# A change to a kernel

A Trainium2 kernel in raw Bass. Each change is traced through the code before it is run; then its result is given, and at the end why.

## The inputs

The reference program's inputs, by name, type and shape:

~~~text
x: float32 [8, 512, 256]
cond_1024: float32 [8, 256]
L0_cond_router_W: float32 [512, 8]
L0_cond_router_bias: float32 [8]
L0_cond_w1: float32 [256, 512]
L0_cond_w3: float32 [256, 512]
L0_cond_w2: float32 [512, 256]
L0_cond_W1e: float32 [8, 256, 256]
L0_cond_W2e: float32 [8, 256, 256]
L1_cond_Wxz: float32 [256, 256]
L1_cond_bxz: float32 [256]
L1_cond_Whz: float32 [256, 256]
L1_cond_bhz: float32 [256]
L1_cond_Wxr: float32 [256, 256]
L1_cond_bxr: float32 [256]
L1_cond_Whr: float32 [256, 256]
L1_cond_bhr: float32 [256]
L1_cond_Wxh: float32 [256, 256]
L1_cond_bxh: float32 [256]
L1_cond_Whh: float32 [256, 256]
L1_cond_bhh: float32 [256]
L1_cond_Whq: float32 [256, 256]
L1_cond_bhq: float32 [256]
~~~

## The kernel

This version passes the check below. Parts that the changes do not touch are left out, as marked.

~~~python
import concourse.bass as bass
from concourse import mybir
from contextlib import ExitStack
def moe_then_gru(nc, x, cond, router_w, router_b, w1, w3, w2, we1, we2,
                 wxz, bxz, whz, bhz, wxr, bxr, whr, bhr, wxh, bxh, whh, bhh, whq, bhq, out):
    F32 = mybir.dt.float32
    F32R = mybir.dt.float32r
    ALU = mybir.AluOpType
    ACT = mybir.ActivationFunctionType
    AX = mybir.AxisListType
    B, T, C = x.shape
    P = 128
    TS = P // B
    NT = T // TS
    KC = C // P
    HS = w1.shape[1]
    NE = we1.shape[0]
    HE = we1.shape[2]
    NSH = HS // P
    NUP = NSH + NE
    NDN = 1 + NE
    NG = 4
    GW = C // NG
    Q = 32
    NI = GW // Q
    GATES = 3
    RW = GATES * GW
    PAIR = 2 * P
# ... lines 29 to 31 left out
    HALF = TS // 2
    ctx = ExitStack()
    with ctx:
        def sb(name, shape, dtype=F32):
            return ctx.enter_context(nc.sbuf_tensor(name, shape, dtype))
        def sem(name):
            return ctx.enter_context(nc.semaphore(name))
        x_all = sb("x_all", [P, NT, C])
        xT_all = sb("xT_all", [P, NT, KC, P])
# ... lines 41 to 47 stand in the diff
        w1_high = sb("w1_high", [P, KC, HS], F32R)
        w3_high = sb("w3_high", [P, KC, HS], F32R)
        w2_sb = sb("w2_sb", [P, NSH, C])
        we1_low = sb("we1_low", [P, NE, KC, HE], F32R)
        we1_high = sb("we1_high", [P, NE, KC, HE], F32R)
        gru_raw = sb("gru_raw", [P, 11, KC, C])
        raw = [gru_raw[:, r, :, :] for r in range(7)]
        ordered = {r: gru_raw[:, 7 + i, :, :] for i, r in enumerate((1, 3, 5, 6))}
        we2_sb = sb("we2_sb", [P, NE, HE // P, C])
        wxT = sb("wxT", [P, KC, NG, RW])
        whT = sb("whT", [P, GATES, NI, C])
# ... lines 59 to 61 left out
        ident = sb("ident", [P, P])
        zeros = sb("zeros", [P, P])
        rank = sb("rank", [P, NE])
        logits = sb("logits", [P, NT, NE])
# ... lines 66 to 71 left out
        gates_all = sb("gates_all", [P, NT, NE])
        best = sb("best", [P, NT])
        den = sb("den", [P, NT])
        rden = sb("rden", [P, NT])
        okay = sb("okay", [P, NT])
        hid = sb("hid", [P, NSH, PAIR])
        hid_e = sb("hid_e", [P, HRING, HE // P, PAIR])
        x_high = sb("x_high", [P, 2, 2, KC, P], F32R)
        x_low = sb("x_low", [P, 2, 2, KC, P], F32R)
        x1T = sb("x1T", [P, 2, KC, P])
        late_x = x_all[:, NT // 2:, :].rearrange("p n c -> p (n c)")
# ... lines 83 to 88 stand in the diff
        xs = spent[:, 0:TS * RW].rearrange("p (t c) -> p t c", t=TS)
        spent = spent[:, TS * RW:]
        later_sig = spent[:, 0:NSH * PAIR].rearrange("p (u t) -> p u t", u=NSH)
        spent = spent[:, NSH * PAIR:]
        xproj = spent[:, 0:NG * RW].rearrange("p (j c) -> p j c", j=NG)
        y_bias, y_out = (spent[:, NG * RW + i * C:NG * RW + (i + 1) * C] for i in range(2))
        yst = spent[:, NG * RW + 2 * C:NG * RW + 3 * C].rearrange("p (i t) -> p i t", i=NI)
        h0_rows = sb("h0_rows", [P, NI, Q])
        t_r = sb("t_r", [P, NI, Q])
        t_z = sb("t_z", [P, NI, Q])
        a_row = sb("a_row", [P, NI, Q])
        t_h = sb("t_h", [P, NI, Q])
        t_rT = sb("t_rT", [P, NI, Q])
        rhT = sb("rhT", [P, NI, B])
        h0T = sb("h0T", [P, NI, Q])
        factors = sb("factors", [P, NI, Q, 2])
        terms = sb("terms", [P, NI, Q, 2])
        hist = sb("hist", [P, TS, NI, B, 2])
        r_bank = ctx.enter_context(nc.psum_tensor("r_bank", [P, 512], F32))
        zc_bank = ctx.enter_context(nc.psum_tensor("zc_bank", [P, 512], F32))
        up_ps = [ctx.enter_context(nc.psum_tensor(f"up_ps{i}", [P, 512], F32)) for i in range(2)]
        dn_ps = [ctx.enter_context(nc.psum_tensor(f"dn_ps{i}", [P, 512], F32)) for i in range(2)]
# ... lines 111 to 117 stand in the diff
        ld_h0 = sem("ld_h0")
        ld_gru = sem("ld_gru")
        ld_bias = sem("ld_bias")
# ... lines 121 to 125 left out
        ident_ready = sem("ident_ready")
        consts_ready = sem("consts_ready")
        ordered_done = sem("ordered_done")
# ... lines 129 to 138 stand in the diff
        score_ready = sem("score_ready")
        gates_ready = sem("gates_ready")
        dve_setup = sem("dve_setup")
        bias_ready = sem("bias_ready")
# ... lines 143 to 148 left out
        acc_done = sem("acc_done")
# ... lines 150 to 152 left out
        xp_ready = sem("xp_ready")
# ... lines 154 to 164 left out
        x_high_ready = sem("x_high_ready")
# ... lines 166 to 179 left out
        y_done = sem("y_done")
        kept_busy = sem("kept_busy")
# ... lines 182 to 200 stand in the diff
        gate_bh = [bhr, bhz, bhh]
        LDR, LDG = 16 * 3, 16 * 7
# ... lines 203 to 209 stand in the diff
            src = tr_ps[m % 2]
            if kind == "x":
                return xT_all[:, 2 * i:2 * i + 2, :, :].rearrange("p n k t -> p (n k t)"), src[:, 0:512], 1.0
            if kind == "cond":
                return condT[:, :, :].rearrange("p k t -> p (k t)"), src[:, 0:C], 1.0
            _, part, gate = WEIGHTS[i]
            s = WSCALE[part][gate]
            if part == "x":
                return wxT[:, :, :, COLS[gate]], src[:, 0:KC * C].rearrange("p (k j n) -> p k j n", k=KC, j=NG), s
            if part == "h":
                return whT[:, gate, :, :].rearrange("p k c -> p (k c)"), src[:, 0:KC * C], s
# ... lines 221 to 227 stand in the diff
        SPAN = 2 * TS
        FIRST_STEP = 5
        NPAIR = NT // 2
# ... lines 231 to 233 left out
        for r in range(SPAN):
            begin = COUNT1 * r + sum(c for at, c in COUNT2.items() if at < r)
            GAP1.append(range(begin, begin + COUNT1))
            UP_GAP2.append(range(begin + COUNT1, begin + COUNT1 + COUNT2.get(r, 0)))
        assert UP_GAP2[-1].stop == len(UNITS) * UP_MM
# ... lines 239 to 249 left out
        GAP2 = [SLOTS[2 * r:2 * r + 2] for r in range(SPAN)]
        assert len(SLOTS) == 2 * SPAN
# ... lines 252 to 257 left out
            ADD2[15 + 2 * g + (g >= NE - 2)] = (g, 0)
            ADD2[16 + 2 * g + (g >= NE - 2)] = (g, 1)
# ... lines 260 to 265 stand in the diff
            sp = s + TS * ((n + 1) % 2)
            return (n + 1) // 2 + (sp >= FIRST_STEP), (sp - FIRST_STEP) % SPAN
        def stages(n):
            return 0 <= n < NT, 0 <= n + 1 < NT, 0 <= n - 1 < NT
        def xp_bank(q):
            return aux if q == 1 else misc
        def x1_bank(t):
            return misc if t % 2 == 0 else aux
        def iterations(body):
            for n in range(NT + 1):
# ... lines 276 to 278 left out
        def _(sp):
            def load_x(i, tiles):
                for n in range(tiles.start, tiles.stop):
                    sp.dma_start(x_all[:, n, :], x[:, n * TS:(n + 1) * TS, :]).then_inc(ld_x[i], 16)
            def load_gru(r):
                sp.dma_start(raw[r][:, :, :], gru_w[r].rearrange("(o p) c -> p o c", p=P)).then_inc(ld_gru, 16)
            load_x(0, slice(0, 2))
            sp.dma_start(w1_raw, w1.rearrange("(k p) h -> p k h", p=P)).then_inc(ld_w13, 16)
            sp.dma_start(w3_raw, w3.rearrange("(k p) h -> p k h", p=P)).then_inc(ld_w13, 16)
            load_x(1, slice(2, EARLY))
            sp.dma_start(rw_sb[:, :, :], router_w.rearrange("(k p) e -> p k e", p=P)).then_inc(ld_router, 16)
            sp.dma_start(cond_tok[:, :], cond.rearrange("b (a c) -> b a c", a=1).to_broadcast([B, TS, C])).then_inc(ld_router, 16)
            sp.dma_start(rbias[:, :], router_b.rearrange("(a e) -> a e", a=1).to_broadcast([P, NE])).then_inc(ld_router, 16)
            sp.dma_start(we1_raw, we1.rearrange("e (k p) h -> p e k h", p=P)).then_inc(ld_we1, 16)
            sp.wait_ge(consts_ready, 1)
            for j in range(NG):
                sp.dma_start(h0_rows[Q * j:Q * j + B, :, :], cond[:, GW * j:GW * (j + 1)].rearrange("b (i q) -> b i q", i=NI)).then_inc(ld_h0, 16)
            for r, _, _ in WEIGHTS:
                load_gru(r)
            sp.dma_start(w2_sb[:, :, :], w2.rearrange("(k p) c -> p k c", p=P)).then_inc(ld_w2, 16)
            sp.dma_start(we2_sb[:, :, :, :], we2.rearrange("e (k p) c -> p e k c", p=P)).then_inc(ld_we2, 16)
            for gate in range(GATES):
                for dst, src in ((bias_rows, gate_bx[gate]), (bias_h, gate_bh[gate])):
                    sp.dma_start(dst[:, :, COLS[gate]], src.rearrange("(a j n) -> a j n", a=1, j=NG)
                                 .to_broadcast([P, NG, GW])).then_inc(ld_bias, 16)
            sp.dma_start(bias_q[:, :], bhq.rearrange("(a c) -> a c", a=1).to_broadcast([P, C])).then_inc(ld_bias, 16)
            load_x(2, slice(EARLY, LATE_X))
# ... lines 306 to 311 stand in the diff
                    sp.dma_start(xs[Q * j:Q * j + B, half * HALF:(half + 1) * HALF, :], src).then_inc(done, 16)
            sp.wait_ge(xp_ready, GATES)
            sp.dma_start(by_token, xproj[:, :, :]).then_inc(xp_stored, 16)
            sp.wait_ge(xp_stored, 16)
            sp.wait_ge(xs_zeroed, 1)
            gate_rows(0, xs_first)
            gate_rows(1, xs_second)
            def body(n, scan, proj, outs):
                if proj:
                    t = n + 1
                    sp.wait_ge(xp_ready, GATES * (t + 1))
                    sp.wait_ge(xs_second, 16 * NG * t)
                    sp.dma_start(by_token, xproj[:, :, :]).then_inc(xp_stored, 16)
                    sp.wait_ge(xp_stored, 16 * (t + 1))
                    sp.wait_ge(seeded_zc, TS * n + HALF)
                    gate_rows(0, xs_first)
                if outs:
                    sp.wait_ge(y_ready, n)
                    sp.dma_start(out[:, (n - 1) * TS:n * TS, :], y_out[:, :]).then_inc(out_stored, 16)
# ... lines 331 to 336 stand in the diff
        def _(pool):
            pool.memset(h0_rows[:, :, :], 0.0).then_inc(ident0, 1)
            pool.memset(ident[:, :], 0.0).then_inc(ident0, 1)
            pool.wait_ge(ident0, 2)
            pool.affine_select(out=ident[:, :], in_=ident[:, :], compare_op=ALU.not_equal, fill=1.0, base=0,
# ... lines 342 to 349 left out
            for r, w in ordered.items():
                for o in range(KC):
                    pool.tensor_copy(w[:, o, :].rearrange("p (i j c) -> p i j c", i=NI, j=NG),
                                     raw[r][:, o, :].rearrange("p (j i c) -> p i j c", j=NG, i=NI)).then_inc(ordered_done, 1)
            pool.wait_ge(tr_done, WEIGHTS_DONE)
            pool.memset(xs, 0.0).then_inc(xs_zeroed, 1)
# ... lines 356 to 363 stand in the diff
            def take_round(e):
                for m in in_round(e):
                    if m % 2 == 0:
                        take(m)
            def score_tanh(i, tiles):
                act.wait_ge(logits_ready, i + 1)
                act.activation(score[:, tiles, :], logits[:, tiles, :], ACT.Tanh, scale=0.5).then_inc(score_ready, 1)
            def consume_up(p, place):
                u, ps = UNITS[place], up_ps[place % 2]
                act.wait_ge(up_done, len(UNITS) * p + place + 1)
                if u < 0:
                    act.activation(sig(p)[:, ~u, :], ps[:, 0:PAIR], ACT.Tanh, scale=0.5).then_inc(sig_done, 1)
                else:
                    if u >= HRING:
                        act.wait_ge(dn_done, turn(2 * p + 1, u - HRING + 1) + 1)
                    elif p > 0:
                        act.wait_ge(dn_done, turn(2 * p - 1, (u - NE) % HRING + NE - HRING + 1) + 1)
                    act.activation(hid_e[:, u % HRING, :, :].rearrange("p k t -> p (k t)"), ps[:, 0:2 * PAIR], ACT.Gelu)\
                       .then_inc(gelu_ready, 1)
            def split_x(p):
                if p > 1:
                    act.wait_ge(up_done, len(UNITS) * (p - 1))
                elif p == 0:
                    act.wait_ge(tr_act, 1)
# ... lines 388 to 394 stand in the diff
                    act.activation(high[:, :, :], raw_w, ACT.Copy).then_inc(w13_high_ready, 1)
            def split_we1(e):
                act.wait_ge(ld_we1, 16)
                act.activation(we1_high[:, e, :, :], we1_raw[:, e, :, :], ACT.Copy).then_inc(we1_high_ready, 1)
            def seed_r(n, s):
                if (n, s) == (0, 0):
                    act.wait_ge(bits_set, 2)
                else:
                    act.wait_ge(tr_ready, NI * (TS * n + s))
                act.activation(r_ps, xs[:, s, 0:GW], ACT.Copy).then_inc(seeded_r, 1)
            def seed_zc(n, s):
                if (n, s) == (0, 0):
                    act.wait_ge(bits_set, 2)
                else:
                    act.wait_ge(th_ready, NI * (TS * n + s))
                act.activation(zc_bank[:, 0:2 * GW], xs[:, s, GW:RW], ACT.Copy).then_inc(seeded_zc, 1)
            def keep_states(t):
                act.wait_ge(hT_ready, NI * (TS * (t + 1) + 1))
                if t > 0:
                    act.wait_ge(y_done, t)
                act.activation(yst[:, :, :].rearrange("p i (b t) -> p i b t", b=B),
                               hist[:, :, :, :, 1].rearrange("p t i b -> p i b t"), ACT.Copy).then_inc(yst_ready, 1)
            def copy_x1T(t):
                act.wait_ge(x1T_done, t + 1)
                act.activation(x1T[:, t % 2, :, :].rearrange("p k t -> p (k t)"), x1_bank(t)[:, 0:C], ACT.Copy).then_inc(x1T_ready, 1)
# ... lines 420 to 428 left out
            for e in range(1, NE):
                split_we1(e)
                if e == 2:
                    score_tanh(0, slice(0, EARLY))
            for e in range(NE):
                consume_up(0, NSH + e)
                take_round(e)
                if e == NE - 2:
                    split_x(1)
            copy_x1T(0)
# ... lines 439 to 448 stand in the diff
            def body(n, scan, proj, outs):
                for s in range(TS):
                    p, r = place_of(n, s)
                    last = s + 1 == TS
                    after = (n, s + 1) if scan and not last else (n + 1, 0) if proj and last else None
                    if scan:
                        for i in range(NI):
                            if i == 0:
                                act.wait_ge(r_done, TS * n + s + 1)
                            act.activation(t_r[:, i, :], r_ps[:, i * Q:(i + 1) * Q], ACT.Tanh, scale=0.5).then_inc(tr_ready, 1)
                        act.wait_ge(z_done, TS * n + s + 1)
                        act.activation(t_z[:, :, :].rearrange("p i q -> p (i q)"), z_ps, ACT.Tanh, scale=0.5).then_inc(tz_ready, 1)
                    if after:
                        if s + 1 == HALF:
                            act.wait_ge(xs_second, 16 * NG * (n + 1))
                        if last:
                            act.wait_ge(xs_first, 16 * NG * (n + 2))
                        seed_r(*after)
                    if scan:
                        act.wait_ge(tz_ready, TS * n + s + 1)
# ... lines 469 to 476 stand in the diff
                                act.wait_ge(c_done, TS * n + s + 1)
                            act.activation(t_h[:, i, :], c_ps[:, i * Q:(i + 1) * Q], ACT.Tanh, scale=-1.0).then_inc(th_ready, 1)
# ... lines 479 to 489 left out
        def _(dve):
            chain = [0]
            def link(ins):
# ... lines 493 to 499 stand in the diff
                return a.rearrange("p (n a) -> p n a", a=1).to_broadcast([P, a.shape[-1], NE])
            def take(m):
                dve.wait_ge(tr_done, m + 1)
                dst, src, s = evacuate(m)
                dve.tensor_scalar(dst, src, s, None, ALU.mult).then_inc(tr_dve, 1)
            def take_round(e):
                for m in in_round(e):
                    if m % 2 == 1:
# ... lines 508 to 518 stand in the diff
            def find_best(tiles):
                return [lambda: link(dve.tensor_reduce(best[:, tiles], sel[:, tiles, :], AX.X, ALU.max)),
                        lambda: link(dve.tensor_tensor(hit[:, tiles, :], sel[:, tiles, :], over_experts(best[:, tiles]), ALU.is_equal)),
                        lambda: link(dve.tensor_tensor(hit[:, tiles, :], hit[:, tiles, :], over_tiles(rank[:, :], tiles), ALU.mult)),
                        lambda: link(dve.tensor_reduce(best[:, tiles], hit[:, tiles, :], AX.X, ALU.max)),
                        lambda: link(dve.tensor_tensor(first[:, tiles, :], hit[:, tiles, :], over_experts(best[:, tiles]), ALU.is_equal))]
            def route(tiles):
                def no_first():
                    link(dve.scalar_tensor_tensor(sel[:, tiles, :], first[:, tiles, :], -1e30, sel[:, tiles, :], ALU.mult, ALU.add))
                def shares():
                    link(dve.scalar_tensor_tensor(rden[:, tiles], rden[:, tiles], SHARE, okay[:, tiles], ALU.mult, ALU.mult))
                def gates():
                    dve.tensor_tensor(gates_all[:, tiles, :], score[:, tiles, :], mask[:, tiles, :], ALU.add).then_inc(gates_ready, 1)
                return [lambda: score_tiles(tiles), lambda: select(tiles), *find_best(tiles),
                        lambda: link(dve.tensor_copy(mask[:, tiles, :], first[:, tiles, :])), no_first, *find_best(tiles),
                        lambda: link(dve.tensor_tensor(mask[:, tiles, :], mask[:, tiles, :], first[:, tiles, :], ALU.add)),
                        lambda: link(dve.tensor_tensor(score[:, tiles, :], score[:, tiles, :], mask[:, tiles, :], ALU.mult)),
                        lambda: link(dve.tensor_reduce(den[:, tiles], score[:, tiles, :], AX.X, ALU.add)),
                        lambda: link(dve.tensor_scalar(okay[:, tiles], den[:, tiles], 1e-9, None, ALU.is_gt)),
                        lambda: link(dve.tensor_scalar(rden[:, tiles], den[:, tiles], 1e-9, None, ALU.add)),
                        lambda: link(dve.reciprocal(rden[:, tiles], rden[:, tiles])), shares,
                        lambda: link(dve.tensor_scalar(okay[:, tiles], okay[:, tiles], -SHARE / TOP_K, SHARE / TOP_K, ALU.mult, ALU.add)),
                        lambda: link(dve.tensor_tensor(score[:, tiles, :], score[:, tiles, :], over_experts(rden[:, tiles]), ALU.mult)),
                        lambda: link(dve.tensor_tensor(mask[:, tiles, :], mask[:, tiles, :], over_experts(okay[:, tiles]), ALU.mult)), gates]
            def gate_biases():
                dve.wait_ge(ld_bias, LDB)
                for gate in range(GATES):
                    dve.tensor_tensor(bias_rows[:, :, COLS[gate]], bias_rows[:, :, COLS[gate]], bias_h[:, :, COLS[gate]], ALU.add).then_inc(bias_ready, 1)
            def shared_silu(p, u):
                dve.wait_ge(sig_done, NSH * p + u + 1)
                dve.scalar_tensor_tensor(sig(p)[:, u, :], sig(p)[:, u, :], 1.0, up_ps[u % 2][:, 0:PAIR], ALU.add, ALU.mult)\
                   .then_inc(silu_done, 1)
            def shared_hidden(p, u):
                dve.wait_ge(silu_done, NSH * p + u + 1)
                dve.tensor_tensor(hid[:, u, :], sig(p)[:, u, :], up_ps[u % 2][:, PAIR:2 * PAIR], ALU.mult).then_inc(shared_ready, 1)
            def split_x(p):
                dve.wait_ge(x_high_ready, p + 1)
# ... lines 556 to 562 stand in the diff
                for i, (low, raw_w, high) in enumerate(((w1_low, w1_raw, w1_high), (w3_low, w3_raw, w3_high))):
                    dve.wait_ge(w13_high_ready, i + 1)
                    dve.tensor_tensor(low[:, :, :], raw_w, high[:, :, :].bitcast(F32), ALU.subtract).then_inc(w13_split, 1)
            def split_we1(e):
                dve.wait_ge(we1_high_ready, e + 1)
                dve.tensor_tensor(we1_low[:, e, :, :], we1_raw[:, e, :, :], we1_high[:, e, :, :].bitcast(F32), ALU.subtract)\
                   .then_inc(we1_split, 1)
            def accumulate(t, g):
# ... lines 571 to 578 stand in the diff
            def add_bias(t, q):
                dve.wait_ge(xp_done, GATES * t + q + 1)
                if q == 0:
                    if t == 0:
                        dve.wait_ge(bias_ready, GATES)
                    else:
                        dve.wait_ge(xp_stored, 16 * t)
                cols = slice(q * C, (q + 1) * C)
                dve.tensor_tensor(xproj[:, :, :].rearrange("p j c -> p (j c)")[:, cols], xp_bank(q)[:, 0:C],
                                  bias_rows[:, :, :].rearrange("p j c -> p (j c)")[:, cols], ALU.add).then_inc(xp_ready, 1)
            def finish_out(t):
# ... lines 590 to 592 left out
                dve.tensor_tensor(y_bias[:, :], aux[:, 0:C], bias_q[:, :], ALU.add).then_inc(y_bias_done, 1)
            def add_x1(t):
                dve.wait_ge(y_bias_done, t + 1)
                if t > 0:
                    dve.wait_ge(out_stored, 16 * t)
                dve.tensor_tensor(y_out[:, :], y_bias[:, :], x_all[:, t, :], ALU.add).then_inc(y_ready, 1)
# ... lines 599 to 610 stand in the diff
            shared(0, 2)
            split_we1(0)
            shared(0, 3)
            split_we1(1)
            dve.wait_ge(logits_done, 1)
            link(dve.tensor_copy(rbase[:, :], misc[:, NT * NE:(NT + 1) * NE]))
            add_base(0, slice(0, EARLY))
# ... lines 618 to 626 left out
            dve.wait_ge(ld_h0, 16 * NG)
            link(dve.transpose(h0T[:, :, :].rearrange("p i q -> p (i q)"), h0_rows[:, :, :].rearrange("p i q -> p (i q)")))
            for i in range(NI):
                dve.tensor_copy(hist[:, TS - 1, i, :, 1], h0T[:, i, 0:B]).then_inc(hT_ready, 1)
# ... lines 631 to 639 left out
                accumulate(0, e)
                accumulate(1, e)
            for q in range(GATES):
# ... lines 643 to 655 stand in the diff
                    g = NI * (TS * n + s)
                    p, r = place_of(n, s)
                    if scan:
# ... lines 659 to 665 left out
                        dve.wait_ge(a_ready, TS * n + s + 1)
                        dve.transpose(factors[:, :, :, 1].rearrange("p i q -> p (i q)"), a_row[:, :, :].rearrange("p i q -> p (i q)"))\
                           .then_inc(aT_done, 1)
                    if 0 <= p < NPAIR and r in SILU1:
# ... lines 670 to 677 stand in the diff
                        for i in range(NI):
                            dve.wait_ge(th_ready, g + i + 1)
# ... lines 680 to 688 left out
                    if r in ADD2 and 0 <= 2 * p + ADD2[r][1] < NT:
                        accumulate(2 * p + ADD2[r][1], ADD2[r][0])
                    if r in BIAS2 and 0 <= 2 * p + BIAS2[r][1] < NT:
# ... lines 692 to 697 stand in the diff
        @block.tensor
        def _(pe):
            pe.wait_ge(ident_ready, 1)
            pe.wait_ge(consts_ready, 1)
            def warm(count):
                for _ in range(count):
                    pe.matmul(aux[:, 0:P], zeros[:, :], zeros[:, :], start=True, stop=True).then_inc(warmed, 1)
            def transposes(m):
                kind, i = GROUPS[m]
# ... lines 707 to 714 stand in the diff
                    blocks = [cond_tok[:, k * P:(k + 1) * P] for k in range(KC)]
                else:
                    r, part, _ = WEIGHTS[i]
                    if part == "x":
                        pe.wait_ge(ld_gru, LDG)
                    else:
                        pe.wait_ge(ordered_done, KC * (list(ordered).index(r) + 1))
                    w = raw[r] if part == "x" else ordered[r]
                    blocks = [w[:, o, k * P:(k + 1) * P] for k in range(KC) for o in range(KC)]
                for at, blk in enumerate(blocks):
                    last = pe.transpose(tr_ps[m % 2][:, at * P:(at + 1) * P], blk, ident[:, :])
                last.then_inc(tr_done, 1)
            def early_logits():
                pe.wait_ge(tr_act, 2)
                pe.wait_ge(tr_dve, 1)
                for i in range(EARLY):
                    for k in range(KC):
                        pe.matmul(misc[:, i * NE:(i + 1) * NE], xT_all[:, i, k, :], rw_sb[:, k, :], start=(k == 0), stop=(k == KC - 1))
# ... lines 733 to 760 stand in the diff
                for j in reversed(range(NG)):
                    done = pe.matmul(ps[Q * j:Q * (j + 1), col:col + cols], lhsT[:, Q * j:Q * (j + 1)], rhs,
                                     start=first, stop=last, tile_position=(0, Q * j), skip_group_check=True)
                return done
            def up(p, m):
                place, half, k, product3 = m // UP_MM, m % UP_MM // (3 * KC), m % (3 * KC) // 3, m % 3
                u = UNITS[place]
                if m % UP_MM == 0:
                    if place == 0:
# ... lines 770 to 774 left out
                    if place < 2:
                        if p > 0:
                            pe.wait_ge(gelu_ready, NE * p - 1 + place)
                    elif place < 2 + NSH:
                        pe.wait_ge(shared_ready, NSH * p + place - 1)
                    else:
                        pe.wait_ge(gelu_ready, NE * p + place - NSH - 1)
# ... lines 782 to 786 left out
                done = pe.matmul(up_ps[place % 2][:, half * PAIR:(half + 1) * PAIR], w, (x_low if low_x else x_high)[:, p % 2, :, k, :],
                                 start=(m % UP_MM == 0), stop=(m % (3 * KC) == 3 * KC - 1), skip_group_check=True)
                if m % UP_MM == UP_MM - 1:
                    done.then_inc(up_done, 1)
            def down(t, g, k):
                cols = slice((t % 2) * P, (t % 2 + 1) * P)
                if k == 0:
                    if g > 0 or t > 1:
# ... lines 795 to 802 stand in the diff
                    if t % 2 == 0:
                        pe.wait_ge(shared_ready, NSH * (t // 2) + k + 1)
                    lhsT, w, chunks = hid[:, k, cols], w2_sb[:, k, :], NSH
# ... lines 806 to 809 left out
                done = product(dn_ps[t % 2], 0, C, lhsT, w, k == 0, k == chunks - 1)
                if k == chunks - 1:
                    done.then_inc(dn_done, 1)
            def transpose_x1(t):
# ... lines 814 to 819 stand in the diff
                    pe.wait_ge(y_bias_done, t - 3)
                for k in range(KC):
                    done = product(x1_bank(t), k * P, P, x_all[:, t, k * P:(k + 1) * P], ident[:, :], k == 0, True)
                done.then_inc(x1T_done, 1)
            def project(t, q, k):
                if k == 0:
                    if q == 0 and t % 2 == 0:
                        pe.wait_ge(x1T_ready, t + 2)
                    if q == 0 and t % 2 == 1:
                        pe.wait_ge(xp_ready, GATES * t)
                    if q == 1 and t % 2 == 1 and t > 1:
                        pe.wait_ge(y_bias_done, t - 2)
                    if q == 2:
                        pe.wait_ge(xp_ready, GATES * t + 1)
                done = product(xp_bank(q), 0, C, x1T[:, t % 2, k, :],
# ... lines 835 to 840 stand in the diff
                    if t + 2 < NT:
                        pe.wait_ge(xp_ready, GATES * (t + 2) + 2)
                    elif t > 0:
                        pe.wait_ge(y_bias_done, t)
                done = product(aux, 0, C, yst[:, i, :], wqT[:, i, :], i == 0, i == NI - 1)
                if i == NI - 1:
                    done.then_inc(y_done, 1)
# ... lines 848 to 853 left out
            def fill_rest(n, p, r, scan):
# ... lines 855 to 857 left out
                for at, slot in enumerate(GAP2[r]):
                    kind, i, d, part = slot or ("none", 0, 0, 0)
                    t = 2 * p + d
                    if kind == "down" and 0 <= t < NT:
                        down(t, i, part)
                    elif kind == "x1" and 0 <= t < NT:
                        transpose_x1(t)
                    elif kind == "proj" and 0 <= t < NT:
                        project(t, i, part)
                    elif kind == "out" and 0 < n <= NT:
# ... lines 868 to 873 stand in the diff
                                     stop=(k == NI - 1), tile_position=(0, Q * j), skip_group_check=True)
                return done
            def keep_busy():
                pe.wait_ge(gelu_ready, NE * NPAIR - 1)
                product(up_ps[0], 0, PAIR, zeros, w2_sb[:, 0, 0:PAIR], True, True).then_inc(kept_busy, 1)
            def unit(p, place):
                for m in range(UP_MM * place, UP_MM * (place + 1)):
                    up(p, m)
            def whole_down(t, g):
                for k in range(NSH if g == 0 else HE // P):
# ... lines 884 to 894 left out
            for e in range(NE):
                unit(0, NSH + e)
                downs = [(e, 0)] if e < 2 else [(0, e - 1), (1, e - 1)]
                for at in range(max(len(ROUND_TR[e]), len(downs))):
# ... lines 899 to 901 left out
                    if at < len(downs):
                        whole_down(*downs[at])
# ... lines 904 to 907 left out
            transpose_x1(1)
            for q in range(GATES):
# ... lines 910 to 933 stand in the diff
                    g = NI * (TS * n + s)
                    p, r = place_of(n, s)
                    if scan:
                        if (n, s) == (0, 0):
                            pe.wait_ge(seeded_r, 1)
                        for k in range(NI):
                            pe.wait_ge(hT_ready, g + k + 1)
                            done = gate_product(r_ps, 0, hT, k)
                        done.then_inc(r_done, 1)
                        pe.wait_ge(seeded_zc, TS * n + s + 1)
                        for k in range(NI):
                            done = gate_product(z_ps, 1, hT, k)
                        done.then_inc(z_done, 1)
                    fill_up(p, r, scan)
                    if scan:
                        for k in range(NI):
                            pe.wait_ge(rhT_ready, g + k + 1)
                            if k == 0:
                                pe.wait_ge(tz_ready, TS * n + s + 1)
                            done = gate_product(c_ps, 2, rhT, k)
                        done.then_inc(c_done, 1)
# ... lines 955 to 974 left out
~~~

## The check

Each version is built for the chip and then run in the instruction-level simulator with its race detector on. The run must end, and the outputs must be finite and agree with the reference within bounds. A version can fail by a data race, a semaphore race, a deadlock, NaN or inf, wrong values, a read of memory that it has not written, or a refusal by the build. The simulator fills memory that was never written with NaN and refuses most reads of bytes that still belong to an earlier tile.

## Change 1, to the kernel above

~~~diff
--- before.py
+++ after.py
@@ -41,7 +41,6 @@
         cond_tok = sb("cond_tok", [P, C])
         condT = sb("condT", [P, KC, P])
         rw_sb = sb("rw_sb", [P, 2 * KC, NE])
-        rw_wide = sb("rw_wide", [P, KC, Q])
         rbias = sb("rbias", [P, NE])
         w1_low = sb("w1_low", [P, KC, HS], F32R)
         w3_low = sb("w3_low", [P, KC, HS], F32R)
@@ -83,6 +82,7 @@
         we1_raw = late_x.rearrange("p (e k h) -> p e k h", e=NE, k=KC)
         first_sig = x_all[:, NT // 2 - 4:NT // 2, :].rearrange("p n c -> p (n c)").rearrange("p (u t) -> p u t", u=NSH)
         late_xT = xT_all[:, NT // 2:, :, :].rearrange("p n k t -> p (n k t)")
+        x_blocks = xT_all[:, 8:10, :, :]
         w1_raw, w3_raw = (late_xT[:, KC * HS * (2 + i):KC * HS * (3 + i)].rearrange("p (k h) -> p k h", k=KC) for i in range(2))
         bias_h = late_xT[:, 0:NG * RW].rearrange("p (j c) -> p j c", j=NG)
         spent = gru_raw[:, :, :, :].rearrange("p r o c -> p (r o c)")
@@ -111,7 +111,7 @@
         misc = ctx.enter_context(nc.psum_tensor("misc", [P, 512], F32))
         aux = ctx.enter_context(nc.psum_tensor("aux", [P, 512], F32))
         r_ps, z_ps, c_ps = r_bank[:, 0:GW], zc_bank[:, 0:GW], zc_bank[:, GW:2 * GW]
-        tr_ps = lg_ps = [r_bank, zc_bank]
+        tr_ps = [r_bank, zc_bank]
         by_token = nc.dram_tensor("gate_inputs_by_token", [P, NG, RW], F32, kind="Internal").ap()
         ld_x = [sem(f"ld_x{i}") for i in range(4)]
         ld_router = sem("ld_router")
@@ -129,10 +129,8 @@
         tr_done = sem("tr_done")
         tr_act = sem("tr_act")
         tr_dve = sem("tr_dve")
-        rw_zeroed = sem("rw_zeroed")
-        rw_ready = sem("rw_ready")
-        lg_done = sem("lg_done")
-        lgT_ready = [sem(f"lgT_ready{h}") for h in range(2)]
+        ld_blocks = [sem(f"ld_blocks{i}") for i in range(2)]
+        late_xT_ready = sem("late_xT_ready")
         logits_done = sem("logits_done")
         logits_ready = sem("logits_ready")
         warmed = sem("warmed")
@@ -182,19 +180,14 @@
         y_bias_done = sem("y_bias_done")
         y_ready = sem("y_ready")
         out_stored = sem("out_stored")
-        XG = NT * KC // 4
-        TG = NT // (2 * NG)
         EARLY = 4
-        LATE_SCORES = 1
         LATE_X = NT // 2 - 4
         WEIGHTS = [(0, "x", 0), (2, "x", 1), (4, "x", 2), (1, "h", 0), (3, "h", 1), (5, "h", 2), (6, "q", 0)]
         WSCALE = {"x": [1.0, 1.0, 1.0], "h": [1.0, 1.0, 0.5], "q": [1.0]}
         HEAD_TR = [("x", 0), ("x", 1), ("cond", 0)]
         ROUND_TR = [[], [("w", 0), ("w", 1)], [], [("w", 2), ("w", 3)], [("w", 4), ("w", 5)], [("w", 6)], [], []]
-        LATE_TR = [[("x", i) for i in at] for at in ((2, 3), (4, 5, 6), (7, 8, 9), (10, 11, 12), (13, 14, 15))]
-        GROUPS = HEAD_TR + sum(ROUND_TR + LATE_TR, [])
+        GROUPS = HEAD_TR + sum(ROUND_TR, [])
         NTR = len(GROUPS)
-        assert NTR == XG + 1 + len(WEIGHTS)
         WEIGHTS_DONE = GROUPS.index(("w", len(WEIGHTS) - 1)) + 1
         gru_w = [wxr, whr, wxz, whz, wxh, whh, whq]
         gate_bx = [bxr, bxz, bxh]
@@ -203,7 +196,7 @@
         LDB = 16 * (2 * GATES + 1)
         COLS = [slice(i * GW, (i + 1) * GW) for i in range(GATES)]
         def in_round(e):
-            sizes = [len(HEAD_TR)] + [len(r) for r in ROUND_TR + LATE_TR]
+            sizes = [len(HEAD_TR)] + [len(r) for r in ROUND_TR]
             return range(sum(sizes[:e + 1]), sum(sizes[:e + 2]))
         def evacuate(m):
             kind, i = GROUPS[m]
@@ -221,7 +214,6 @@
             return wqT[:, :, :].rearrange("p k c -> p (k c)"), src[:, 0:KC * C], s
         def sig(p):
             return first_sig if p == 0 else later_sig
-        lgT = [spent[:, NG * RW:NG * RW + 2 * C], later_sig[:, 0:2, :].rearrange("p u t -> p (u t)")]
         UNITS = [~0, ~1, ~2, ~3] + list(range(NE))
         NGR = 1 + NE
         UP_MM = 2 * KC * 3
@@ -260,6 +252,16 @@
         BIAS2 = {3: (0, -2), 4: (1, -2), 5: (2, -2), 9: (0, -1), 10: (1, -1), 11: (2, -1)}
         FINISH2, RESIDUAL1 = (6, 12), (7, 13)
         X_HIGH2, X_LOW2 = 26, 27
+        LATE_XT2 = {2: (0, 0), 7: (0, 1), 13: (1, 0), 15: (1, 1)}
+        LOGITS2 = {17: (0, 0), 18: (0, 1), 19: (1, 0), 20: (1, 1)}
+        BASE1, TANH1, ROUTE1 = 21, 22, 23
+        BLOCK_LOADS = NG * 2 * KC
+        def place_xT(t):
+            return t if t < EARLY else EARLY + t % 4
+        def pair_xT(p):
+            at = place_xT(2 * p)
+            return xT_all[:, at:at + 2, :, :].rearrange("p n k t -> p (n k t)")
+        ADD2_ROUTED = 17
         def turn(t, g):
             return 2 * (NGR * (t // 2) + g) + t % 2
         def place_of(n, s):
@@ -306,6 +308,15 @@
             sp.wait_ge(shared_ready, NSH)
             sp.wait_ge(we1_split, NE)
             load_x(3, slice(LATE_X, NT))
+            def load_blocks(t):
+                for j in range(NG):
+                    for b in range(2):
+                        for k in range(KC):
+                            src = x[b::2, t * TS:(t + 1) * TS, k * P + Q * j:k * P + Q * (j + 1)].rearrange("i t c -> t i c")
+                            sp.dma_start(x_blocks[Q * j + TS * b:Q * j + TS * (b + 1), t % 2, k, :]
+                                         .rearrange("t (i c) -> t i c", i=NG), src).then_inc(ld_blocks[t % 2], 16)
+            load_blocks(EARLY)
+            load_blocks(EARLY + 1)
             def gate_rows(half, done):
                 for j in range(NG):
                     src = by_token[:, j, :].rearrange("(b t) c -> b t c", b=B)[:, half * HALF:(half + 1) * HALF, :]
@@ -331,6 +342,9 @@
                 if proj:
                     sp.wait_ge(seeded_zc, TS * (n + 1))
                     gate_rows(1, xs_second)
+                if EARLY <= n + EARLY + 2 < NT:
+                    sp.wait_ge(late_xT_ready, KC * (n + 1))
+                    load_blocks(n + EARLY + 2)
             iterations(body)
             sp.wait_ge(out_stored, 16 * NT)
         @block.gpsimd
@@ -356,8 +370,6 @@
         @block.scalar
         def _(act):
             def take(m):
-                if GROUPS[m] == ("x", XG // 2):
-                    act.wait_ge(bias_ready, GATES)
                 act.wait_ge(tr_done, m + 1)
                 dst, src, s = evacuate(m)
                 act.activation(dst, src, ACT.Copy, scale=s).then_inc(tr_act, 1)
@@ -388,7 +400,7 @@
                 else:
                     act.wait_ge(tr_dve, 1)
                 act.activation(x_high[:, p % 2, :, :, :].rearrange("p n k t -> p (n k t)"),
-                               xT_all[:, 2 * p:2 * p + 2, :, :].rearrange("p n k t -> p (n k t)"), ACT.Copy).then_inc(x_high_ready, 1)
+                               pair_xT(p), ACT.Copy).then_inc(x_high_ready, 1)
             def split_w13():
                 act.wait_ge(ld_w13, 32)
                 for raw_w, high in ((w1_raw, w1_high), (w3_raw, w3_high)):
@@ -439,10 +451,6 @@
             copy_x1T(1)
             for place in range(NSH):
                 consume_up(1, place)
-                take_round(NE + place)
-            take_round(NE + NSH)
-            act.wait_ge(lg_done, 1)
-            act.activation(lgT[0], lg_ps[0][:, :], ACT.Copy).then_inc(lgT_ready[0], 1)
             act.wait_ge(xs_first, 16 * NG)
             seed_r(0, 0)
             seed_zc(0, 0)
@@ -469,8 +477,8 @@
                         act.activation(a_row[:, :, :], t_z[:, :, :], ACT.Copy, bias=0.5, scale=-0.5).then_inc(a_ready, 1)
                     if outs and s == 0:
                         keep_states(n - 1)
-                    if (n, s) == (0, LATE_SCORES + 1):
-                        score_tanh(1, slice(EARLY, NT))
+                    if EARLY <= 2 * p + 2 < NT and r == TANH1:
+                        score_tanh(p, slice(2 * p + 2, 2 * p + 4))
                     if scan:
                         for i in range(NI):
                             if i == 0:
@@ -493,7 +501,6 @@
                 chain[0] += 1
                 ins.then_inc(dve_setup, 1)
                 dve.wait_ge(dve_setup, chain[0])
-            dve.memset(rw_wide[:, :, :], 0.0).then_inc(rw_zeroed, 1)
             def over_tiles(a, tiles):
                 return a.rearrange("p (a e) -> p a e", a=1).to_broadcast([P, tiles.stop - tiles.start, NE])
             def over_experts(a):
@@ -508,11 +515,11 @@
                         take(m)
             def add_base(i, tiles):
                 dve.wait_ge(logits_done, i + 1)
-                dve.tensor_tensor(logits[:, tiles, :], (misc, dn_ps[0])[i][:, tiles.start * NE:tiles.stop * NE].rearrange("p (n e) -> p n e", e=NE),
+                dve.tensor_tensor(logits[:, tiles, :], misc[:, 0:(tiles.stop - tiles.start) * NE].rearrange("p (n e) -> p n e", e=NE),
                                   over_tiles(rbase[:, :], tiles), ALU.add).then_inc(logits_ready, 1)
             def score_tiles(tiles):
                 dve.wait_ge(consts_ready, 1)
-                dve.wait_ge(score_ready, 1 if tiles.start == 0 else 2)
+                dve.wait_ge(score_ready, max(tiles.start // 2, 1))
                 link(dve.tensor_scalar(score[:, tiles, :], score[:, tiles, :], 0.5, 0.5, ALU.mult, ALU.add))
             def select(tiles):
                 link(dve.tensor_tensor(sel[:, tiles, :], score[:, tiles, :], over_tiles(rbias[:, :], tiles), ALU.add))
@@ -556,7 +563,7 @@
                 if p > 1:
                     dve.wait_ge(up_done, len(UNITS) * (p - 1))
                 dve.tensor_tensor(x_low[:, p % 2, :, :, :].rearrange("p n k t -> p (n k t)"),
-                                  xT_all[:, 2 * p:2 * p + 2, :, :].rearrange("p n k t -> p (n k t)"),
+                                  pair_xT(p),
                                   x_high[:, p % 2, :, :, :].rearrange("p n k t -> p (n k t)").bitcast(F32), ALU.subtract)\
                    .then_inc(x_split, 1)
             def split_w13():
@@ -571,8 +578,10 @@
                 dve.wait_ge(dn_done, turn(t, g) + 1)
                 if g > 0:
                     dve.wait_ge(acc_done, turn(t, g - 1) + 1)
-                if g == 1 and t in (0, EARLY):
-                    dve.wait_ge(gates_ready, 1 if t == 0 else 2)
+                if g == 0 and t in (EARLY, LATE_X):
+                    dve.wait_ge(ld_x[2 + (t == LATE_X)], 16 * ((LATE_X - EARLY) if t == EARLY else (NT - LATE_X)))
+                if g == 1 and t % 2 == 0:
+                    dve.wait_ge(gates_ready, max(t // 2, 1))
                 dve.scalar_tensor_tensor(x_all[:, t, :], dn_ps[t % 2][:, 0:C],
                                          0.5 * SHARE if g == 0 else gates_all[:, t, g - 1:g],
                                          x_all[:, t, :], ALU.mult, ALU.add).then_inc(acc_done, 1)
@@ -599,12 +608,11 @@
             def shared(p, u):
                 shared_silu(p, u)
                 shared_hidden(p, u)
+            def late_xT(t, k):
+                dve.wait_ge(ld_blocks[t % 2], 16 * BLOCK_LOADS * ((t - EARLY) // 2 + 1))
+                dve.transpose(xT_all[:, place_xT(t), k, :], x_blocks[:, t % 2, k, :]).then_inc(late_xT_ready, 1)
             split_x(0)
             split_w13()
-            dve.wait_ge(ld_router, LDR)
-            dve.wait_ge(rw_zeroed, 1)
-            for k in range(KC):
-                dve.tensor_copy(rw_wide[:, k, 0:NE], rw_sb[:, k, :]).then_inc(rw_ready, 1)
             shared(0, 0)
             shared(0, 1)
             take(1)
@@ -643,13 +651,20 @@
                 add_bias(0, q)
             for u in range(NSH):
                 shared(1, u)
-                take_round(NE + u)
-            take_round(NE + NSH)
-            dve.wait_ge(lg_done, 2)
-            dve.tensor_copy(lgT[1], lg_ps[1][:, :]).then_inc(lgT_ready[1], 1)
+            for k in range(KC):
+                late_xT(EARLY, k)
             add_bias(1, 0)
             add_bias(1, 1)
-            ROUTE1 = dict(enumerate([lambda: add_base(1, slice(EARLY, NT)), *route(slice(EARLY, NT))], LATE_SCORES))
+            def late_routing(p, r):
+                if r == BASE1 and EARLY <= 2 * p + 2 < NT:
+                    add_base(p, slice(2 * p + 2, 2 * p + 4))
+                ahead = 1 if r >= ROUTE1 else 0
+                first_tile, at = 2 * (p + ahead), (r - ROUTE1) % SPAN
+                if EARLY <= first_tile < NT:
+                    ops = route(slice(first_tile, first_tile + 2))
+                    assert ROUTE1 - SPAN + len(ops) <= ADD2_ROUTED
+                    if at < len(ops):
+                        ops[at]()
             def body(n, scan, proj, outs):
                 for s in range(TS):
                     old = hist[:, (s - 1) % TS, :, :, 1]
@@ -670,8 +685,7 @@
                         shared_silu(p, SILU1[r])
                     if outs and r in RESIDUAL1:
                         add_x1(n - 1)
-                    if TS * n + s in ROUTE1:
-                        ROUTE1[TS * n + s]()
+                    late_routing(p, r)
                     if scan:
                         dve.wait_ge(aT_done, TS * n + s + 1)
                         dve.scalar_tensor_tensor(terms[:, :, 0:B, 1], factors[:, :, 0:B, 1], 1.0, old, ALU.subtract, ALU.mult)
@@ -692,6 +706,8 @@
                         add_bias(2 * p + BIAS2[r][1], BIAS2[r][0])
                     if outs and r in FINISH2:
                         finish_out(n - 1)
+                    if r in LATE_XT2 and EARLY < 2 * p + 2 + LATE_XT2[r][0] < NT:
+                        late_xT(2 * p + 2 + LATE_XT2[r][0], LATE_XT2[r][1])
                     if 0 < p + 1 < NPAIR and r == X_LOW2:
                         split_x(p + 1)
             iterations(body)
@@ -707,8 +723,7 @@
                 if m >= 2:
                     pe.wait_ge(tr_act if m % 2 == 0 else tr_dve, m // 2)
                 if kind == "x":
-                    part = (2 * i >= 2) + (2 * i >= EARLY) + (2 * i >= LATE_X)
-                    pe.wait_ge(ld_x[part], 16 * ((2, EARLY, LATE_X, NT)[part] - (0, 2, EARLY, LATE_X)[part]))
+                    pe.wait_ge(ld_x[i], 16 * 2)
                     blocks = [x_all[:, 2 * i + n, k * P:(k + 1) * P] for n in range(2) for k in range(KC)]
                 elif kind == "cond":
                     pe.wait_ge(ld_router, LDR)
@@ -733,28 +748,9 @@
                 for k in range(KC):
                     last = pe.matmul(misc[:, NT * NE:(NT + 1) * NE], condT[:, k, :], rw_sb[:, KC + k, :], start=(k == 0), stop=(k == KC - 1))
                 last.then_inc(logits_done, 1)
-            def late_logits():
-                pe.wait_ge(rw_ready, KC)
+            def set_bits():
                 pe.wait_ge(tr_act, (NTR + 1) // 2)
                 pe.wait_ge(tr_dve, NTR // 2)
-                for h in range(2):
-                    for k in range(KC):
-                        for j in range(NG):
-                            first_tile = (h * NG + j) * TG
-                            last = pe.matmul(lg_ps[h][Q * j:Q * (j + 1), :], rw_wide[:, k, :],
-                                             xT_all[:, first_tile:first_tile + TG, k, :],
-                                             start=(k == 0), stop=(k == KC - 1), tile_position=(0, Q * j), skip_group_check=True)
-                    last.then_inc(lg_done, 1)
-            def logits_by_token():
-                pe.wait_ge(acc_done, turn(0, NE) + 1)
-                for h in range(2):
-                    pe.wait_ge(lgT_ready[h], 1)
-                    for i in range(TG):
-                        last = pe.matmul(dn_ps[0][:, 0:NT * NE].rearrange("p (h j i e) -> p h i j e", h=2, j=NG, i=TG)[:, h, i, :, :],
-                                         lgT[h][:, i * P:(i + 1) * P],
-                                         ident[:, :].rearrange("p (j q) -> p j q", j=NG)[:, :, 0:NE], start=True, stop=True)
-                last.then_inc(logits_done, 1)
-            def set_bits():
                 for ps in (r_bank, zc_bank):
                     pe.matmul(ps[:, 0:2 * GW], zeros[:, :], zeros[:, 0:2 * GW], start=True, stop=True).then_inc(bits_set, 1)
             def product(ps, col, cols, lhsT, rhs, first, last):
@@ -795,8 +791,6 @@
                         pe.wait_ge(acc_done, turn(t, g - 1) + 1)
                     if t == 0 and g == 0:
                         pe.wait_ge(ld_w2, 16)
-                    if t == 2 and g == 0:
-                        pe.wait_ge(logits_ready, 2)
                     if t == 0 and g == 1:
                         pe.wait_ge(ld_we2, 16)
                 if g == 0:
@@ -814,6 +808,8 @@
                 pe.wait_ge(acc_done, turn(t, NGR - 1) + 1)
                 if t < 2:
                     pe.wait_ge(logits_ready, 1)
+                if t >= EARLY - 2 and t % 2 == 0 and t + 2 < NT:
+                    pe.wait_ge(logits_ready, t // 2 + 1)
                 elif t % 2 == 0:
                     pe.wait_ge(xp_ready, GATES * t)
                 elif t > 3:
@@ -835,6 +831,14 @@
                                wxT[:, k, :, :].rearrange("p j c -> p (j c)")[:, q * C:(q + 1) * C], k == 0, k == KC - 1)
                 if k == KC - 1:
                     done.then_inc(xp_done, 1)
+            def tile_logits(t, k):
+                if k == 0:
+                    pe.wait_ge(late_xT_ready, KC * (t - EARLY + 1))
+                    if t % 2 == 0:
+                        pe.wait_ge(xp_ready, GATES * (t - 2))
+                done = product(misc, t % 2 * NE, NE, xT_all[:, place_xT(t), k, :], rw_sb[:, k, :], k == 0, k == KC - 1)
+                if t % 2 == 1 and k == KC - 1:
+                    done.then_inc(logits_done, 1)
             def output(t, i):
                 if i == 0:
                     pe.wait_ge(yst_ready, t + 1)
@@ -868,6 +872,8 @@
                         output(n - 1, part)
                     elif scan and p >= NPAIR and at == 0:
                         keep_busy()
+                if r in LOGITS2 and EARLY <= 2 * p + 2 + LOGITS2[r][0] < NT:
+                    tile_logits(2 * p + 2 + LOGITS2[r][0], LOGITS2[r][1])
             def gate_product(ps, gate, lhsT, k):
                 for j in reversed(range(NG)):
                     done = pe.matmul(ps[Q * j:Q * j + B, :], lhsT[:, k, :], whT[:, gate, k, j * GW:(j + 1) * GW], start=False,
@@ -910,24 +916,12 @@
                 for k in range(KC):
                     project(0, q, k)
             up_begin = GAP1[SPAN - FIRST_STEP - TS].start
-            for place in range(NSH):
-                unit(1, place)
-                for _ in LATE_TR[place]:
-                    transposes(m)
-                    m += 1
-            for at in range(UP_MM * NSH, up_begin):
+            set_bits()
+            for at in range(up_begin):
                 up(1, at)
-            for _ in LATE_TR[NSH]:
-                transposes(m)
-                m += 1
-            late_logits()
             for q in range(2):
                 for k in range(KC):
                     project(1, q, k)
-            pe.wait_ge(lgT_ready[0], 1)
-            pe.wait_ge(lgT_ready[1], 1)
-            set_bits()
-            logits_by_token()
             def body(n, scan, proj, outs):
                 for s in range(TS):
                     hT = hist[:, (s - 1) % TS, :, :, 1]
~~~

### Trace

1. The diff, in order:
   - `rw_wide` goes. `x_blocks = xT_all[:, 8:10]` arrives.
   - `lg_ps` and five semaphores go. `ld_blocks[2]` and `late_xT_ready` arrive.
   - The groups shrink to `HEAD_TR` plus `ROUND_TR`, and `lgT` goes.
   - New tables `LATE_XT2`, `LOGITS2`, `BASE1`, `TANH1`, `ROUTE1`, and functions `place_xT`, `pair_xT`.
   - SP gains `load_blocks`.
   - ACT loses the `bias_ready` wait and the late takes. Its split reads `pair_xT`, and its tanh runs per pair.
   - DVE: `add_base` reads `misc`, counts change, `accumulate` gains `ld_x` waits, and `late_xT` and `late_routing` arrive.
   - PE: the `ld_x` wait changes, the late logits go, `set_bits` moves, the `transpose_x1` waits change, and `tile_logits` arrives.

2. Sizes. `ROUND_TR` has 8 rounds, so NE=8. The old late groups run to ("x",15), two tiles each, so NT=32. Two-way `b` with four `i` gives B=8, TS=16, SPAN=32. `xT_all` groups fill 512 columns, so KC=2 and C=256. LATE_X=12, NPAIR=16, NTR=10.

3. Does a blockwise transpose give the right matrix? The Trainium skill (VectorE page) says DVE transposes 32×32 blocks independently. Output partition 32j+c, column 32i+r therefore comes from input partition 32j+r, column 32i+c. The load puts `x[b::2]` entry i, time t, channel kP+32j+c at partition 32j+16b+t, column 32i+c. Token 32i+r has batch 2i+r//16 and time r%16, which is the same element. Each tile takes 4·2·2=16 DMAs, matching `BLOCK_LOADS`, for 256 counts.

4. Aliases. `x_blocks` is tiles 8 and 9. Late tiles go to slots 4 to 7. `w1_raw`, `w3_raw` and `bias_h` start at tile 16. With only x groups 0 and 1 evacuated, nothing later writes over `bias_h`, so the dropped `bias_ready` wait guarded a write that no longer exists. The local `def late_xT` shadows the outer view only inside DVE, after the views were built.

5. Calendar. `place_of(0,s)` gives p=1, r=11..26. n=1 gives p=1, r=27..31, then p=2, r=0..10. n=2 gives p=2, r=11..26. Tile 4 is transposed before the body, tile 5 at n=0 (r=13,15), tile 6 at n=1 (r=2,7), tile 7 at n=2. Generally this is n=t-5.

6. Can a block load overwrite unread blocks, or arrive too late? SP at n loads tile n+6 after `late_xT_ready >= 2(n+1)`, meaning tiles through n+4 = t-2 are done. That is the previous user of the same half. n=0: wait 2, load 6. n=1: wait 4, load 7. n=25: wait 52, load 31. The count reaches that in iteration n-1 or earlier, and the transpose of t falls in iteration t-5, after the load in t-6. `ld_blocks` targets are 256, 512, and so on, and the next load is issued only after the previous target was consumed, so no increment mixes. All 16 DMAs are waited for in full.

7. Overwriting xT slots: tile 8 (n=3) takes the slot of tile 4. Its readers are PE logits at p=1, r=17,18, the ACT split at r=26 and the DVE split at r=27. DVE waited for `logits_done` in `add_base` at r=21 and for `x_high_ready` in its split. All three are ordered before the n=3 transpose.

8. Does ACT read slots 4 and 5 with no wait on `late_xT_ready`? Its split waits only on `up_done` for p>1. However, `score_tanh(1, ...)` at r=22 waited for `logits_ready >= 2`. DVE raised that after `logits_done >= 2`, which PE raised after `late_xT_ready >= 4`. That chain covers both tiles before r=26. The later pairs repeat it.

9. `misc`. Tile 4, k=0 waits `late_xT_ready >= 2` and `xp_ready >= 6`. The six come from tiles 0 and 1, whose last, `add_bias(1,2)`, runs at r=11. The old contents have been read by then. Tile 5 takes columns 8..15. Its `start=True` clears bits but not data, and tile 4's two-matmul group has ended, so the PSUM rule is met. Between k=0 at r=17 and k=1 at r=18 the slots of `GAP2` run. Their filling lines are left out. BIAS2 at 3..5 and 9..11 places the misc projections earlier, and the x1 transpose of tile 2p needs expert sums of which g=7 comes only at r=30,31.

10. The new `if` in `transpose_x1` breaks the old `elif` chain. t=0: `logits_ready` 1, then `xp_ready >= 0`. t=1: one wait. t=2: `logits_ready >= 2`. t=28: 15. t=30: `xp_ready >= 90`. For t=2..28, is the lost `xp_ready >= 3t` needed? `tile_logits(t+2,0)` waited for exactly `GATES * t` before those logits, so it is implied. The total is 1+14=15 increments of both logits semaphores, so 15 is reachable.

11. Routing counts: 2+5+2+5+11=25 operations. At r=23..31 `at` is 0..8 for pair p+1, and at r=0..15 it is 9..24 for pair p. Gates finish at r=15, and `(g=1,d=0)` sits at r=17. The assertion gives 16 <= 17. `gates_ready` for t=4 must be 2 and is 2; for t=2 it is 1; for t=30 it is 15. `score_ready >= 2` at r=23 follows ACT at r=22, which follows DVE at r=21, which follows PE at r=20. Each wait looks back to an earlier step, so no cycle appears.

12. Removed waits on DVE. `ld_router` went with `rw_wide`, while `select` reads `rbias`. PE waited for `LDR` before the cond transpose, and DVE waits for `logits_done >= 1` afterwards, so the order remains. `x_all` tiles 4..31 lost PE's load waits. The DVE waits at t=4 (16·8) and t=12 (16·20) equal the issued counts, and DVE's order carries them to later tiles. PE's x1 transpose follows `acc_done`.

13. `set_bits` moved ahead of pair 1. It waits `tr_act >= 5` and `tr_dve >= 5`; ten groups alternate, five each, all taken in rounds 0..7. No later transpose touches `r_bank` or `zc_bank`, and ACT's first seeds wait `bits_set` 2. `ld_x[i]` with 32 matches two tiles for i=0 and 1.

14. Weighing. No fault follows from the printed lines. The riskiest new access is ACT's `pair_xT(2)` read, closed by `act.wait_ge(logits_ready, i + 1)` in the preceding tanh. Next is the shared use of `misc`, closed by `pe.wait_ge(xp_ready, GATES * (t - 2))` and the `logits_ready` wait in `transpose_x1`. The remaining doubt is the unprinted contents of `GAP2`. The forecast is a pass.

Verdict before the run: it passes the check (chance of passing: 85 in 100).

### Result

The version passed the check. It also gave the right result on a Trainium2 chip.

## Why change 1 passed

A near version failed with a semaphore race:

~~~text
SemaphoreRace: DVE (I-9316) waits for semaphore $119 ld_blocks >= 256, which can be met by SP (I-113) (incremented it to 16), SP (I-114) (incremented it to 32), SP (I-115) (incremented it to 48), SP (I-116) (incremented it to 64), SP (I-117) (incremented it to 80), SP (I-118) (incremented it to 96), SP (I-119) (incremented it to 112), SP (I-120) (incremented it to 128), SP (I-121) (incremented it to 144), SP (I-122) (incremented it to 160), SP (I-123) (incremented it to 176), SP (I-124) (incremented it to 192), SP (I-125) (incremented it to 208), SP (I-126) (incremented it to 224), SP (I-127) (incremented it to 240), SP (I-128) (incremented it to 256) and also by SP (I-129) (incremented it t [cut]
~~~

From that version to this one:

~~~diff
--- before.py
+++ after.py
@@ -130,5 +130,5 @@
         tr_act = sem("tr_act")
         tr_dve = sem("tr_dve")
-        ld_blocks = sem("ld_blocks")
+        ld_blocks = [sem(f"ld_blocks{i}") for i in range(2)]
         late_xT_ready = sem("late_xT_ready")
         logits_done = sem("logits_done")
@@ -315,5 +315,5 @@
                             src = x[b::2, t * TS:(t + 1) * TS, k * P + Q * j:k * P + Q * (j + 1)].rearrange("i t c -> t i c")
                             sp.dma_start(x_blocks[Q * j + TS * b:Q * j + TS * (b + 1), t % 2, k, :]
-                                         .rearrange("t (i c) -> t i c", i=NG), src).then_inc(ld_blocks, 16)
+                                         .rearrange("t (i c) -> t i c", i=NG), src).then_inc(ld_blocks[t % 2], 16)
             load_blocks(EARLY)
             load_blocks(EARLY + 1)
@@ -610,5 +610,5 @@
                 shared_hidden(p, u)
             def late_xT(t, k):
-                dve.wait_ge(ld_blocks, 16 * BLOCK_LOADS * (t - EARLY + 1))
+                dve.wait_ge(ld_blocks[t % 2], 16 * BLOCK_LOADS * ((t - EARLY) // 2 + 1))
                 dve.transpose(xT_all[:, place_xT(t), k, :], x_blocks[:, t % 2, k, :]).then_inc(late_xT_ready, 1)
             split_x(0)
~~~

The easiest place to break is the opening of the block loads. SP issues `load_blocks(EARLY)` and `load_blocks(EARLY + 1)` back to back, 16 DMAs each, 32 in flight with no wait between. The near version counted them on one `ld_blocks`. DVE's wait for 256 before the first transpose could be met by I-113 to I-128 and also by I-129, the seventeenth DMA, which belongs to tile 5. The count would then not prove that tile 4 had landed.

The rule, seen in the message and stated by the Trainium skill's DMA page, is that DMAs in flight together must not share a semaphore when a wait on it takes only part of their total. `.then_inc(ld_blocks[t % 2], 16)` separates the two tiles, and the DVE target becomes `(t - EARLY) // 2 + 1` times 256.

Within one half the next load is held by `sp.wait_ge(late_xT_ready, KC * (n + 1))`. At n=0 the wait is 2, so both transposes of tile 4 are finished before tile 6 is loaded. At n=1 it is 4, so tile 5 is finished before tile 7. At n=25 it is 52, covering tile 29 before tile 31. The same wait stops a load from overwriting blocks not yet transposed. Each half thus has only the 16 increments of one tile outstanding. The chip run agreed; the near version on a chip was not run.

The trace in hindsight. The forecast was right. Step 6 decided it: it tied each load of a half to `late_xT_ready` and found that no increments mix. It did not spell out that tiles 4 and 5 are in flight together at the start, the case the near version failed on.

Step 4 is false in "`w1_raw`, `w3_raw` and `bias_h` start at tile 16": only `bias_h` does. With KC=2 and HS=512 the weights start 2048 elements further on, at tiles 24 and 28. Its conclusion stands, since the late tiles use slots 4 to 7 and the blocks slots 8 and 9.

Step 13 is false in "all taken in rounds 0..7": `in_round(0)` starts at group 3, so the rounds hold only the seven weight groups, and the three of `HEAD_TR` are taken outside them, as in DVE's `take(1)`. The counts of five and five stand.

Step 9 rested partly on the left-out contents of `GAP2`; the pass settles that doubt for this version in the simulator.

To carry over. When a change streams tiles by many DMAs into two buffer halves, check that each wait's full count can come only from the DMAs of its own tile and of the earlier tiles in its half, first for the tiles issued before any wait and then for each reuse of a half.
